# A change to a kernel

A Trainium2 kernel in raw Bass. Each change is traced through the code before it is run; then its result is given, and at the end why.

## The inputs

From the reference program:

~~~python
kernel_name = 'mk_early_fusion_embed_d1_tok_img512_r4_985651'
~~~

The reference program's inputs, by name, type and shape:

~~~text
x: float32 [4, 512, 64, 2]
x_txt: int32 [4, 77]
mask_BS_f1_0: float32 [4, 77]
L0_tok_w1: float32 [64, 8]
L0_tok_w2: float32 [64, 8]
L0_tok_w3: float32 [64, 64]
L0_tok_w4: float32 [64, 8]
L0_tok_w5: float32 [64, 8]
L0_tok_w6: float32 [64, 64]
L0_tok_w7: float32 [64, 8]
L0_tok_w8: float32 [64, 8]
L0_tok_w9: float32 [64, 64]
L0_tok_w10: float32 [64, 8]
L0_tok_w11: float32 [64, 8]
L0_tok_w12: float32 [64, 64]
L0_tok_alpha: float32 [1]
L0_tok_gamma: float32 [1]
L0_txt_item_emb: float32 [100001, 128]
L0_txt_pos_emb: float32 [200, 128]
L0_txt_Wq: float32 [4, 128, 128]
L0_txt_bq: float32 [4, 128]
L0_txt_Wk: float32 [4, 128, 128]
L0_txt_bk: float32 [4, 128]
L0_txt_Wv: float32 [4, 128, 128]
L0_txt_bv: float32 [4, 128]
L0_txt_Wo: float32 [4, 128, 128]
L0_txt_bo: float32 [4, 128]
L0_txt_ln1_g: float32 [4, 128]
L0_txt_ln1_b: float32 [4, 128]
L0_txt_ln2_g: float32 [4, 128]
L0_txt_ln2_b: float32 [4, 128]
L0_txt_W1: float32 [4, 128, 512]
L0_txt_b1: float32 [4, 512]
L0_txt_W2: float32 [4, 512, 128]
L0_txt_b2: float32 [4, 128]
L0_txt_lnf_g: float32 [128]
L0_txt_lnf_b: float32 [128]
L0_attn_W_q: float32 [128, 128]
L0_attn_W_k: float32 [128, 128]
L0_attn_W_v: float32 [512, 128]
L0_attn_W_out: float32 [128, 512]
L0_ffn_ln_g: float32 [128]
L0_ffn_ln_b: float32 [128]
L0_ffn_Wq: float32 [128, 128]
L0_ffn_Wk: float32 [128, 128]
L0_ffn_Wv: float32 [128, 128]
L0_ffn_Wo: float32 [128, 128]
L0_ffn_qn_g: float32 [64]
L0_ffn_kn_g: float32 [64]
L0_ffn_gate_W: float32 [128, 8]
L0_ffn_gate_b: float32 [8]
L0_ffn_W1: float32 [8, 128, 512]
L0_ffn_b1: float32 [8, 512]
L0_ffn_W2: float32 [8, 512, 128]
L0_ffn_b2: float32 [8, 128]
~~~

## The kernel

This version passes the check below. Parts that the changes do not touch are left out, as marked.

~~~python
from contextlib import ExitStack
import concourse.bass as bass
from concourse import mybir
F32 = mybir.dt.float32
F32R = mybir.dt.float32r
BF16 = mybir.dt.bfloat16
I32 = mybir.dt.int32
U32 = mybir.dt.uint32
ALU = mybir.AluOpType
ACT = mybir.ActivationFunctionType
AX = mybir.AxisListType
P = 128
BATCH, TOK, CH = 4, 512, 64
TXT = 77
D = 2 * CH
TT = TOK // P
TILES = TT + 1
T = TOK + TXT
ROWS = [P] * TT + [TXT]
NEG = -1.0e30
DQ = CH // 8
UNITS = 4 * TT
# ... lines 23 to 27 left out
FH, FD = 2, 64
# ... lines 29 to 43 left out
def fusion_kernel(nc, A, out):
    ctx = ExitStack()
    with ctx:
# ... lines 47 to 62 left out
        ident = sb("ident", [P, P])
# ... lines 64 to 69 left out
        hhalf = sb("hhalf", [P, FH])
# ... lines 71 to 75 left out
        qkg = sb("qkg", [P, FH])
# ... lines 77 to 125 left out
        xT = sb1("xT", [P, TOK])
# ... lines 127 to 132 left out
        nmax = sb1("nmax", [P, UNITS])
        psum_e = sb1("psum_e", [P, UNITS])
        rsum = sb1("rsum", [P, UNITS])
# ... lines 136 to 189 left out
        lqbd = sb2("lqbd", [P, 2, 2, P])
        la = sb2("la", [P, 2, LH, P])
        lo = sb2("lo", [P, 2, 4, P])
        lsbd = sb2("lsbd", [P, 2, LH * LV])
        linear_part.close()
        w2_h = sb("w2_h", [P, E * EK, D], F32R)
        w2_l = sb("w2_l", [P, E * EK, D], F32R)
        attention_part = ExitStack()
        def sb3(name, shape, dt=F32):
            return attention_part.enter_context(nc.sbuf_tensor(name, shape, dt))
        BANK_LQ, BANK_LTXT, BANK_LK, BANK_LV = 0, 1, 2, 3
        COL_LK, COL_LQ = P, 2 * P
        TILE_ORDER = [3, 4, 2, 1, 0]
        FU = 2 * FH * TILES
        kv = sb3("kv", [P, 2, TILES, 2 * D])
        sq = sb3("sq", [P, 2, TILES, D])
        ss = sb3("ss", [P, 2, TILES, FH])
        ssr = sb3("ssr", [P, 2, TILES, FH])
        sqT = sb3("sqT", [P, 2, TP])
        ssq = sb3("ssq", [P, 2, TILES, FH])
        rq = sb3("rq", [P, 2, TILES, FH])
        fq = sb3("fq", [P, 2, FH, T])
# ... lines 212 to 218 stand in the diff
        frs = sb3("frs", [P, FU])
        foT = sb3("foT", [P, 2, T])
        attention_part.close()
        hid = sb("hid", [P, 4, TOK])
        hid_h = sb("hid_h", [P, 2, EK, TOK], F32R)
        hid_l = sb("hid_l", [P, 2, EK, TOK], F32R)
        gated = sb("gated", [P, 2, TOK])
        acc = sb("acc", [P, TOK])
        gimg_d = nc.dram_tensor("gimg_d", (E * BATCH * TT, P), F32).ap()
        gtxt_d = nc.dram_tensor("gtxt_d", (E * len(TXT_ROWS), P), F32).ap()
        gimg_rows = gimg_d.rearrange("(e t) p -> e (t p)", e=E)
        gtxt_rows = gtxt_d.rearrange("(e t) p -> e (t p)", e=E)
        ps = ctx.enter_context(nc.psum_tensor("ps", [P, 8, 512], F32))
        psf = ps[:, :, :].rearrange("p b n -> p (b n)")
        def banks(first, width, rows_=P):
            return psf[0:rows_, first * 512:first * 512 + width]
        S = {}
        for n in ("""const_pool x_loaded qk_weights qk_repeated qk_high params txt_ids txt_embed params_later setup_psum setup_done
                  proj_full xT_ready q_ready k_ready va_ready vb_ready
                  score_full max_ready prob_ready probT_full probT_ready batch_done oT_ready out_full out_done
                  wq_loaded wk_loaded wv_loaded wo_loaded w1_loaded w2_loaded
                  tx_stat tx_rstd tx_resid tx_norm tx_normT tx_hT tx_k tx_q tx_v tx_kbd tx_qs tx_vs
                  tx_score tx_shift tx_exp tx_pt tx_pT tx_pv tx_ctx tx_ct tx_cT tx_o
                  tx_f1 tx_g tx_f2 seq_tok
                  block_params l_weights e_loaded e_high e_split l_wT l_wT_done
                  stat_tok stat_h
# ... lines 245 to 251 stand in the diff
        gate_in = [sem(f"gate_in{e}") for e in range(E)]
        AT_NORM1, AT_TURN1, AT_PROJECT = 1, 2, 3
        AT_SCORES = [4, 5, 6, 7]
        AT_TURN = [5, 6, 7, 8]
        AT_VALUES = [6, 7, 8, 9]
        AT_CTX_TURN, AT_OUT, AT_NORM2, AT_TURN2, AT_UP, AT_DOWN = 10, 11, 12, 15, 16, 17
        AT_SPLIT = 14
        BATCHES = UNITS // 4
        AT_BATCH_VALUES = [[5, 6, 7, 8], [10, 10, 11, 11], [13, 13, 14, 14], [17, 17, 17, 17]]
# ... lines 261 to 267 stand in the diff
        BANK_TX = 4
        BANK_TV, BANK_TQ, BANK_TK = 5, 6, 7
        BANK_TY, BANK_TPT, BANK_TC = 5, 6, 7
        BANKS_UP = [5, 6, 7, 4]
        def unit(n):
            batch, m = divmod(n, 4)
            return 2 * (batch // 2) + m % 2, 2 * (batch % 2) + m // 2
        block = ctx.enter_context(nc.Block())
        def nth(turn, per_turn, k):
            return turn * per_turn + k
        def add_bias(pool, rows_, l):
            pool.tensor_tensor(tx_res[:, :, :], tx[:, :, :],
                               rows_[:, bass.ds(l, 1), :].broadcast_to([TXT, BATCH, D]), ALU.add).then_inc(S["tx_resid"], 1)
        @block.sync
        def _(sp):
            tokw = [("w1", 0, 0), ("w4", 0, 1), ("w7", 1, 2), ("w10", 1, 3)]
            tokk = [("w2", 0, 0), ("w5", 1, 1), ("w8", 1, 2), ("w11", 0, 3)]
            tokv = [("w3", 0, 0), ("w6", 1, 1), ("w9", 1, 2), ("w12", 0, 3)]
            sp.dma_start(x_in[:, :, :], A["x"][0].rearrange("(t p) c s -> p t (c s)", p=P)).then_inc(S["x_loaded"], 16)
            sp.dma_start(tok_idx[:, :], A["x_txt"].rearrange("b s -> s b"), allow_slow_non_contiguous=True).then_inc(S["txt_ids"], 16)
            sp.wait_ge(S["const_pool"], 1)
# ... lines 289 to 343 left out
            for h in range(FH):
                load("l_weights", vrow_f[VEC["qn"]:VEC["qn"] + 1, h * FD:(h + 1) * FD], A["L0_ffn_qn_g"].unsqueeze(0))
                load("l_weights", vrow_f[VEC["kn"]:VEC["kn"] + 1, h * FD:(h + 1) * FD], A["L0_ffn_kn_g"].unsqueeze(0))
# ... lines 347 to 386 left out
        def _(pool):
            pool.memset(w_qk_in[:, :, :, :], 0.0)
            pool.memset(w_tv[:, :], 0.0)
            pool.memset(ident[:, :], 0.0)
            pool.drain().then_inc(S["const_pool"], 1)
            pool.affine_select(out=ident[:, :], in_=ident[:, :], compare_op=ALU.not_equal, fill=1.0,
# ... lines 393 to 477 left out
            deviations(slice(TT, TILES_ALL, TILES), BATCH)
            for s in range(2):
                linear_input(s * TILES + TT).then_inc(S["la_norm_txt"], 1)
            for p in range(PAIRS):
                for i in range(TILES):
                    for s in range(2):
# ... lines 484 to 489 left out
                        r = ROWS[i]
# ... lines 491 to 525 left out
            for p in range(PAIRS):
                ten = lambda buffer: buffer[:, 0:FH * TILES].rearrange("p (t h) -> p t h", h=FH)
# ... lines 528 to 541 left out
                for k in range(EK):
                    part = slice((p * EK + k) * EK, (p * EK + k + 1) * EK)
# ... lines 544 to 547 left out
                for s in range(2):
                    pool.wait_ge(S["y_high"], nth(p, 2, s + 1))
                    for cols in (bass.ds((2 * p + s) * TOK, TOK), bass.ds(BATCH * TOK + (2 * p + s) * TXT, TXT)):
                        op = pool.tensor_tensor(y_l[:, cols], y_all[:, cols], y_h[:, cols].bitcast(F32), ALU.subtract)
                    op.then_inc(S["y_split"], 1)
        @block.tensor
        def _(pe):
            def transpose(dst, src, rows_in):
                return pe.transpose(dst, src, ident[0:rows_in, 0:rows_in])
# ... lines 557 to 560 left out
                mm.then_inc(S["proj_full"], 1)
            def tok_project_qk(b):
                pe.wait_ge(S["xT_ready"], nth(b, 1, 1))
                for k, bank in enumerate((BANK_Q, BANK_K)):
                    pe.matmul(ps[:, bank, :], w_qk[:, k, :, :].rearrange("p a r -> p (a r)"), xT[:, :], start=True, stop=True).then_inc(S["proj_full"], 1)
            def tok_project_v(b):
                for half in range(2):
                    if half == 1:
                        pe.wait_ge(S["out_done"], nth(b, BATCHES, 1))
                    for t in range(2):
                        tile_ = 2 * half + t
                        mm = pe.matmul(ps[:, BANK_V + half, t * 256:(t + 1) * 256], xT[:, tile_ * P:(tile_ + 1) * P],
                                       w_tv[:, :], start=True, stop=True)
                    mm.then_inc(S["proj_full"], 1)
            def tok_scores(b, n):
                a, i = unit(n)
                if n == 0:
                    pe.wait_ge(S["q_ready"], nth(b, 1, 1))
                    pe.wait_ge(S["k_ready"], nth(b, 1, 1))
                if n >= 2:
                    pe.wait_ge(S["prob_ready"], nth(b, UNITS, n - 1))
                rows_ = slice(32 * a, 32 * a + 3 * DQ)
                pe.matmul(ps[:, BANK_S + n % 2, :], qT[rows_, i * P:(i + 1) * P], kT[rows_, :], start=True, stop=True).then_inc(S["score_full"], 1)
            def tok_turn(b, n):
                pe.wait_ge(S["prob_ready"], nth(b, UNITS, n + 1))
                if n == 0:
                    pe.wait_ge(S["va_ready"], nth(b, 1, 1))
                    pe.wait_ge(S["vb_ready"], nth(b, 1, 1))
                else:
                    pe.wait_ge(S["probT_ready"], nth(b, UNITS, n))
                for j in range(TT):
                    mm = transpose(ps[:, BANK_T, j * P:(j + 1) * P], prob[:, n % 2, j * P:(j + 1) * P], P)
                mm.then_inc(S["probT_full"], 1)
            def tok_batch_values(b, k, j):
                if j == 0:
                    pe.wait_ge(S["probT_ready"], nth(b, UNITS, 4 * k + 4))
                    pe.wait_ge(S["out_done"], nth(b, BATCHES, k + 1))
                for h in range(2):
                    a = 2 * (k // 2) + h
                    mm = pe.matmul(ps[h * CH:(h + 1) * CH, BANK_O, 0:2 * P], v_tok[:, j, a * CH:(a + 1) * CH], probT[:, k % 2, h, j, :],
                                   start=(j == 0), stop=(j == TT - 1))
                if j == TT - 1:
                    mm.then_inc(S["batch_done"], 1)
            def tok_turn_back(b, k):
                pe.wait_ge(S["oT_ready"], nth(b, BATCHES, k + 1))
                for i in range(2):
                    mm = transpose(ps[:, BANK_O, (2 + i) * P:(3 + i) * P], oT[:, i * P:(i + 1) * P], P)
                mm.then_inc(S["out_full"], 1)
            def keep_warm(n):
                for _ in range(WARM.get(n, 0)):
                    pe.matmul(ps[:, BANK_WARM, :], ident[:, :], xT[:, :], start=True, stop=True)
            def txt_turn_norm(l, k):
                pe.wait_ge(S["tx_norm"], nth(l, 2, k))
                for b in range(BATCH):
                    mm = transpose(ps[:, BANK_TX, b * TXT:(b + 1) * TXT], tx_n[:, b, :], TXT)
                mm.then_inc(S["tx_normT"], 1)
            def txt_project(l):
                pe.wait_ge(S["tx_hT"], nth(l, 2, 1))
                pe.wait_ge(S["wk_loaded"], nth(l, 16, 16))
                pe.matmul(ps[:, BANK_TK, 0:SEQ4], w_k[:, :], hT[:, :], start=True, stop=True).then_inc(S["tx_k"], 1)
                pe.wait_ge(S["wq_loaded"], nth(l, 16, 16))
                pe.matmul(ps[:, BANK_TQ, 0:SEQ4], w_q[:, :], hT[:, :], start=True, stop=True).then_inc(S["tx_q"], 1)
                pe.wait_ge(S["wv_loaded"], nth(l, 16, 16))
                for b in range(BATCH):
                    mm = pe.matmul(ps[0:TXT, BANK_TV, b * D:(b + 1) * D], hT[:, b * TXT:(b + 1) * TXT], w_v[:, :], start=True, stop=True)
                mm.then_inc(S["tx_v"], 1)
            def txt_scores(l, b):
                if b == 0:
                    pe.wait_ge(S["tx_qs"], nth(l, 1, 1))
                    pe.wait_ge(S["tx_vs"], nth(l, 1, 1))
                else:
                    pe.wait_ge(S["tx_shift"], nth(l, BATCH, b))
                pe.wait_ge(S["tx_kbd"], nth(l, BATCH, b + 1))
                for g in range(2):
                    pe.matmul(ps[0:TXT, BANK_TX + g, 0:HALF], tqT[:, b * TXT:(b + 1) * TXT],
                              kbd[:, b, g * HALF:(g + 1) * HALF], start=True, stop=False)
# ... lines 637 to 662 left out
                mm.then_inc(S["tx_ct"], 1)
            def txt_out(l):
                pe.wait_ge(S["tx_cT"], nth(l, 1, 1))
                pe.wait_ge(S["wo_loaded"], nth(l, 16, 16))
                for b in range(BATCH):
                    mm = pe.matmul(ps[0:TXT, BANK_TY, b * D:(b + 1) * D], cT[:, b * TXT:(b + 1) * TXT], w_o[:, :], start=True, stop=True)
                mm.then_inc(S["tx_o"], 1)
            def txt_up(l):
                pe.wait_ge(S["tx_hT"], nth(l, 2, 2))
                pe.wait_ge(S["w1_loaded"], nth(l, 16, 16))
                for j in range(KT):
                    pe.matmul(ps[:, BANKS_UP[j], 0:SEQ4], w_1[:, j * P:(j + 1) * P], hT[:, :], start=True, stop=True).then_inc(S["tx_f1"], 1)
            def txt_down(l):
                pe.wait_ge(S["tx_g"], nth(l, KT, KT))
                pe.wait_ge(S["w2_loaded"], nth(l, 16, 16))
                for b in range(BATCH):
                    for j in range(KT):
                        mm = pe.matmul(ps[0:TXT, BANK_TY, b * D:(b + 1) * D], gact[:, j, b * TXT:(b + 1) * TXT],
                                       w_2[:, j, :], start=(j == 0), stop=(j == KT - 1))
                mm.then_inc(S["tx_f2"], 1)
            def first_loop_turn(t, last=False):
                tok_project_v(t)
                for n in range(UNITS + 2):
                    if n < UNITS:
                        tok_scores(t, n)
                    keep_warm(n)
                    if n == AT_TURN1:
                        txt_turn_norm(t, 1)
                    if n == AT_PROJECT:
                        txt_project(t)
                    if n in AT_VALUES:
                        txt_values(t, AT_VALUES.index(n))
                    if n in AT_SCORES:
                        txt_scores(t, AT_SCORES.index(n))
                    if n in AT_TURN:
                        txt_turn_probs(t, AT_TURN.index(n), 0)
                    if n == AT_CTX_TURN:
                        txt_turn_ctx(t)
                    if n == AT_OUT:
                        txt_out(t)
                    if n == UNITS and not last:
                        tok_turn_x(t + 1)
                    if n == UNITS and last:
                        pe.wait_ge(S["l_weights"], 16 * (4 + 4 + 2 * FH))
                        for k in range(4):
                            mm = transpose(ps[:, BANK_XT, k * P:(k + 1) * P], w_lraw[:, k, :], P)
                        mm.then_inc(S["l_wT"], 1)
                    if n == AT_TURN2:
                        txt_turn_norm(t, 2)
                    if 1 <= n <= UNITS:
                        tok_turn(t, n - 1)
                    if n == UNITS + 1 and not last:
                        tok_project_qk(t + 1)
                    if n == UNITS + 1 and last:
# ... lines 717 to 728 left out
                    if n in AT_BATCH_BACK:
                        tok_turn_back(t, AT_BATCH_BACK.index(n))
                    if n in AT_TURN:
                        txt_turn_probs(t, AT_TURN.index(n), 1)
# ... lines 733 to 753 left out
            def turn_linear(p, s, tiles):
                for i in tiles:
                    r = ROWS[i]
# ... lines 757 to 759 left out
            def turn_tiles(s):
                for i in range(TILES):
                    r = ROWS[i]
# ... lines 763 to 766 left out
            PAIR_ROWS = P // 4
            def la_scores(p, s, i):
                r = ROWS[i]
# ... lines 770 to 772 left out
                for g in range(4):
                    rows_ = slice(g * PAIR_ROWS, (g + 1) * PAIR_ROWS)
                    mm = pe.matmul(ps[0:r, BA + g, 0:2 * r], lk[rows_, s, i * P:i * P + r],
                                   lqbd[rows_, s, :, 0:r], start=True, stop=True)
                mm.then_inc(S["la_at"], 1)
            def la_outputs(p, s, i):
                r = ROWS[i]
                bank = BO + s
                if i >= 1:
                    pe.wait_ge(S["la_sbd"], nth(p, 2 * TT, 2 * (i - 1) + s + 1))
                    pe.wait_ge(S["seq_tile"], nth(p, 2 * TILES, 2 * (i - 1) + s + 1))
                    for g in range(4):
                        pe.matmul(ps[:, bank, g * r:(g + 1) * r], lsbd[:, s, g * P:(g + 1) * P], lq[:, s, i * P:i * P + r],
                                  start=(g == 0), stop=False, skip_group_check=True)
                pe.wait_ge(S["la_masked"], nth(p, 2 * TILES, 2 * i + s + 1))
                for h in range(LH):
                    p0, g = LV * (h % 2), h // 2
                    mm = pe.matmul(ps[p0:p0 + LV, bank, g * r:(g + 1) * r], lv[0:r, s, i, h * LV:(h + 1) * LV],
                                   la[0:r, s, h, 0:r], start=(i == 0 and h < 2), stop=True, skip_group_check=True)
                mm.then_inc(S["la_ot"], 1)
            def la_state(p, s, i):
                if i >= 1:
                    pe.wait_ge(S["la_sbd"], nth(p, 2 * TT, 2 * (i - 1) + s + 1))
                for g in range(4):
                    rows_ = slice(g * PAIR_ROWS, (g + 1) * PAIR_ROWS)
                    mm = pe.matmul(ps[rows_, BS + s, 0:2 * LV], lktok[:, s, i, rows_], lv[:, s, i, 2 * g * LV:2 * (g + 1) * LV],
                                   start=(i == 0), stop=(i == TT - 1), skip_group_check=True)
                mm.then_inc(S["la_state"], 1)
            def la_project(p, s, i):
                r = ROWS[i]
# ... lines 803 to 807 left out
            for p in range(PAIRS):
# ... lines 809 to 840 left out
                def spread(dst, s, i):
                    r = ROWS[i]
# ... lines 843 to 884 left out
                            la_state(p, s, i)
                for s in range(2):
                    la_project(p, s, TT)
            pe.wait_ge(S["lin_free"], BATCH + 2)
            pe.wait_ge(S["block_params"], 16 * (6 + E))
            units = [(i, h, s) for i in TILE_ORDER for h in range(FH) for s in range(2)]
            def fa_scores(p, n):
                i, h, s = units[n]
                r, width = ROWS[i], min((i + 1) * P, T)
                if n >= 2:
                    pe.wait_ge(S["fa_exp"], nth(p, FU, n - 1))
                else:
                    pe.wait_ge(S["fa_qT"], nth(p, 2 * FH, FH * (s + 1)))
                    pe.wait_ge(S["fa_kT"], nth(p, 2, s + 1))
                    pe.wait_ge(S["fa_ssq_sb"], nth(p, 2, s + 1))
                lhsT = fq[:, s, h, i * P:i * P + r]
                for c, w in ((0, min(width, 512)), (512, width - 512)):
                    if w > 0:
                        pe.matmul(ps[0:r, 4 * s + c // 512, 0:w], lhsT, fk[:, s, c:c + w],
                                  start=True, stop=False, skip_group_check=True)
                c0 = 4 * s * 512 + i * P
# ... lines 906 to 912 stand in the diff
                pe.wait_ge(S["fa_pn"], nth(p, FU, n + 1))
                if n >= 2:
                    wait_pT(p, n - 2)
                for j in range(i + 1):
# ... lines 917 to 934 stand in the diff
                    pe.wait_ge(S["y_done"], nth(p, 2, s + 1))
                    pe.wait_ge(S["fa_xn"], nth(p, 2, s + 1))
                    turn_tiles(s).then_inc(S["fa_xT"], 1)
                for s in range(2):
                    pe.wait_ge(S["fa_hT"], nth(p, 2, s + 1))
                    for i in range(TILES):
                        if i >= 2:
                            pe.wait_ge(S["fa_kv_sb"], nth(p, 2 * TILES, s * TILES + i - 1))
                        pe.matmul(ps[:, 4 * s + 2 + i % 2, 0:2 * D], sT[:, s, i * P:(i + 1) * P], w_fqkv[:, D:3 * D],
                                  start=True, stop=True).then_inc(S["fa_kv"], 1)
                    wide(4 * s, w_fqkv[:, 0:D], sT[:, s, :], TP).then_inc(S["fa_q"], 1)
                for s in range(2):
                    pe.wait_ge(S["fa_sqT"], nth(p, 2, s + 1))
                    for i in range(TILES):
                        mm = pe.matmul(ps[:, 4 * s + 1, 2 * P + FH * i:2 * P + FH * (i + 1)], sqT[:, s, i * P:(i + 1) * P], hhalf[:, :],
                                       start=True, stop=True)
                    mm.then_inc(S["fa_ssq"], 1)
                for s in range(2):
                    pe.wait_ge(S["fa_norm"], nth(p, 2, s + 1))
                    for i in range(TILES):
                        r = ROWS[i]
                        c0 = (4 * s + 2) * 512 + i * P
                        mm = transpose(psf[:, c0:c0 + r], kv[0:r, s, i, 0:D], r)
                    mm.then_inc(S["fa_T"], 1)
                for n in range(FU + 3):
                    if n < FU:
# ... lines 961 to 968 stand in the diff
            pe.wait_ge(S["y_done"], BATCH + 2)
            pe.wait_ge(S["e_split"], BATCH)
            for j, r in enumerate([P] * (BATCH * TT) + TXT_ROWS):
                mm = pe.matmul(ps[0:r, 7, j * E:(j + 1) * E], y_all[:, j * P:j * P + r], w_gate[:, :], start=True, stop=True)
            mm.then_inc(S["g_ps"], 1)
            pe.wait_ge(S["y_split"], BATCH)
            pe.wait_ge(S["w2_split"], PAIRS)
            def turn_gates():
                pe.wait_ge(S["g_ready"], 1)
                transpose(ps[:, 6, 0:P], gate_img[:, :, :].rearrange("p e t -> p (e t)"), P)
                transpose(ps[0:E * len(TXT_ROWS), 6, P:2 * P], gate_txt[:, :, :].rearrange("p e t -> p (e t)"), P).then_inc(S["g_turned"], 1)
            def experts(c, rows, cols, first=False):
                width = sum(rows)
                def up(e):
                    for f in range(EK):
                        n = e * EK + f
                        if n >= 4:
                            pe.wait_ge(S["up_done"], nth(c, E * EK, n - 3))
                        for k, (w, y) in enumerate(((w1_h, y_h), (w1_h, y_l), (w1_l, y_h))):
                            mm = pe.matmul(ps[:, n % 4, 0:width], w[:, e, f * P:(f + 1) * P], y[:, cols], start=(k == 0), stop=(k == 2))
                        mm.then_inc(S["up"], 1)
# ... lines 990 to 1012 left out
            experts(0, [P] * TT, slice(0, TOK), first=True)
            with pe.Fori(1, BATCH) as c:
                experts(c, [P] * TT, bass.ds(c * TOK, TOK))
            experts(BATCH, TXT_ROWS, slice(BATCH * TOK, POS))
            turn_back(BATCH, TXT_ROWS)
        @block.vector
        def _(dve):
# ... lines 1020 to 1033 left out
            def tok_max(b, n):
                dve.wait_ge(S["score_full"], nth(b, UNITS, n + 1))
                dve.tensor_reduce(nmax[:, n:n + 1], ps[:, n % 2, :], AX.X, ALU.max, negate=True).then_inc(S["max_ready"], 1)
            def tok_out(b, k):
                s, i0, units_ = k // 2, 2 * (k % 2), slice(4 * k, 4 * k + 4)
                dve.wait_ge(S["prob_ready"], nth(b, UNITS, 4 * k + 4))
# ... lines 1040 to 1106 left out
            def first_loop_turn(t, last=False):
                for n in range(UNITS + 2):
                    if 2 <= n < UNITS:
# ... lines 1110 to 1121 left out
                    if n in AT_VALUES:
                        txt_context(t, AT_VALUES.index(n))
                    if n in AT_SCORES:
                        txt_shift(t, AT_SCORES.index(n))
# ... lines 1126 to 1133 left out
                    if n == UNITS + 1 and not last:
                        tok_queries_keys(t + 1)
                    if n in AT_BATCH_OUT:
                        tok_out(t, AT_BATCH_OUT.index(n))
                    if AT_NORM2 <= n < AT_NORM2 + 2:
                        normalise_part(t, 2, n - AT_NORM2)
                    if n == UNITS + 1:
# ... lines 1141 to 1160 left out
            for part in range(3):
                cols = slice(part * DQ, (part + 1) * DQ)
# ... lines 1163 to 1169 left out
            dve.tensor_reduce(hhalf[:, :], hmask[:, :].rearrange("p (h j) -> p h j", h=FH), AX.X, ALU.add)
# ... lines 1171 to 1197 left out
            def la_cols(text):
                return slice(TOK, T) if text else slice(0, TOK)
# ... lines 1200 to 1242 left out
            def la_mask(p, s, i):
                r = ROWS[i]
# ... lines 1245 to 1254 left out
            def la_residual(p, s, i):
                r = ROWS[i]
# ... lines 1257 to 1320 left out
            for h in range(FH):
                rows_ = slice(h * FD, (h + 1) * FD)
                dve.scalar_tensor_tensor(qkg[rows_, h:h + 1], vcol_f[rows_, VEC["qn"]:VEC["qn"] + 1], FD ** 0.5,
                                         vcol_f[rows_, VEC["kn"]:VEC["kn"] + 1], ALU.mult, ALU.mult)
            dve.drain()
            units = [(i, h, s) for i in TILE_ORDER for h in range(FH) for s in range(2)]
            def rowmax(p, n):
                i, h, s = units[n]
                r, width = ROWS[i], min((i + 1) * P, T)
                dve.wait_ge(S["fa_s"], nth(p, FU, n + 1))
                dve.tensor_reduce(fnm[0:r, n:n + 1], banks(4 * s, width, r), AX.X, ALU.max, negate=True)
                dve.drain()
                if n < 2:
                    dve.wait_ge(S["fa_rq"], nth(p, 2, s + 1))
                dve.tensor_tensor(fnb[0:r, n:n + 1], fnm[0:r, n:n + 1], rq[0:r, s, i, h:h + 1], ALU.mult).then_inc(S["fa_max"], 1)
            def scale(p, n):
                i, h, s = units[n]
                r, width = ROWS[i], min((i + 1) * P, T)
                dve.wait_ge(S["fa_exp"], nth(p, FU, n + 1))
                dve.reciprocal(frs[0:r, n:n + 1], fsum[0:r, n:n + 1])
                dve.drain()
# ... lines 1342 to 1358 stand in the diff
                    dve.tensor_scalar(sT[:, s, 0:T], banks(4 * s, T), vcol_f[:, VEC["fg"]:VEC["fg"] + 1],
                                      vcol_f[:, VEC["fc"]:VEC["fc"] + 1], ALU.mult, ALU.add).then_inc(S["fa_hT"], 1)
                def lengths(s):
                    for i in range(TILES):
                        dve.wait_ge(S["fa_kv_sb"], nth(p, 2 * TILES, s * TILES + i + 1))
                        dve.tensor_tensor(sq[:, s, i, :], kv[:, s, i, 0:D], kv[:, s, i, 0:D], ALU.mult)
                    dve.drain()
                    dve.tensor_reduce(ss[:, s, :, :], sq[:, s, :, :].rearrange("p t (h d) -> p t h d", d=FD), AX.X, ALU.add).then_inc(S["fa_ss"], 1)
                def head_queries(s):
                    dve.wait_ge(S["fa_q"], nth(p, 2, s + 1))
                    for h in range(FH):
                        dve.tensor_scalar(fq[:, s, h, :], banks(4 * s, T), qkg[:, h:h + 1], None, ALU.mult).then_inc(S["fa_qT"], 1)
                for s in range(2):
                    lengths(s)
                    head_queries(s)
                for s in range(2):
                    dve.wait_ge(S["fa_rs"], nth(p, 2, s + 1))
                    k4 = kv[:, s, :, 0:D].rearrange("p t (h d) -> p t h d", d=FD)
                    dve.tensor_tensor(k4, k4, ssr[:, s, :, :].unsqueeze(3).broadcast_to([P, TILES, FH, FD]), ALU.mult).then_inc(S["fa_norm"], 1)
                for s in range(2):
# ... lines 1379 to 1391 stand in the diff
                        op = dve.tensor_copy(y_h[:, cols], y_all[:, cols])
                    op.then_inc(S["y_high"], 1)
            dve.memset(lg[:, :, :], 0.0)
            dve.wait_ge(S["g_ps"], 1)
            dve.drain()
            for rows_, t0, t1 in ((P, 0, GT - 1), (TXT_ROWS[-1], GT - 1, GT)):
                dve.tensor_tensor(lg[0:rows_, t0:t1, :], ps[0:rows_, 7, t0 * E:t1 * E].rearrange("p (t e) -> p t e", e=E),
                                  gb_r[0:rows_, :].unsqueeze(1).broadcast_to([rows_, t1 - t0, E]), ALU.add)
            dve.drain()
            dve.tensor_reduce(lgm[:, :], lg[:, :, :], AX.X, ALU.max, negate=True)
            dve.drain()
            dve.tensor_tensor(lg[:, :, :], lg[:, :, :], lgm[:, :].unsqueeze(2).broadcast_to([P, GT, E]), ALU.add).then_inc(S["g_shift"], 1)
            dve.wait_ge(S["g_exp"], 1)
            dve.tensor_reduce(lgm[:, :], lg[:, :, :], AX.X, ALU.add)
            dve.drain()
            dve.reciprocal(lgm[:, :], lgm[:, :])
            dve.drain()
            for part, t0, t1 in ((gate_img, 0, BATCH * TT), (gate_txt, BATCH * TT, GT)):
                op = dve.tensor_tensor(part[:, :, :].rearrange("p e t -> p t e"), lg[:, t0:t1, :],
                                       lgm[:, t0:t1].unsqueeze(2).broadcast_to([P, t1 - t0, E]), ALU.mult)
            op.then_inc(S["g_ready"], 1)
# ... lines 1413 to 1474 left out
        def _(act):
            def tok_exp(b, n):
                act.wait_ge(S["max_ready"], nth(b, UNITS, n + 1))
                if n >= 2:
                    act.wait_ge(S["probT_full"], nth(b, UNITS, n - 1))
                act.activation(prob[:, n % 2, :], ps[:, n % 2, :], ACT.Exp, bias=nmax[:, n:n + 1],
                               accum_out=psum_e[:, n:n + 1]).then_inc(S["prob_ready"], 1)
            def tok_probT(b, n):
                act.wait_ge(S["probT_full"], nth(b, UNITS, n + 1))
# ... lines 1484 to 1487 left out
                act.activation(probT[:, k % 2, m % 2, :, i * P:(i + 1) * P], ps[:, BANK_T, :].rearrange("p (j t) -> p j t", j=TT),
                               ACT.Copy).then_inc(S["probT_ready"], 1)
            def tok_oT(b, k):
                act.wait_ge(S["batch_done"], nth(b, BATCHES, k + 3))
                act.activation(oT[:, :], ps[:, BANK_O, 0:2 * P], ACT.Copy).then_inc(S["oT_ready"], 1)
# ... lines 1493 to 1495 left out
            def txt_pT(l, b, g):
                act.wait_ge(S["tx_pt"], nth(l, 2 * BATCH, 2 * b + g + 1))
                act.activation(tpT[:, b, g * HALF:(g + 1) * HALF], ps[0:TXT, BANK_TPT, 0:HALF], ACT.Copy).then_inc(S["tx_pT"], 1)
# ... lines 1499 to 1503 left out
            def tok_xT(b):
                act.wait_ge(S["proj_full"], nth(b, 5, 1))
                act.activation(xT[:, :], ps[:, BANK_XT, :], ACT.Copy).then_inc(S["xT_ready"], 1)
            def tok_high(b):
                for k, (high, bank) in enumerate(((q_high, BANK_Q), (k_high, BANK_K))):
                    act.wait_ge(S["proj_full"], nth(b, 5, k + 2))
                    act.activation(high[:, :], ps[:, bank, :], ACT.Copy).then_inc(S["qk_high"], 1)
            def first_loop_turn(t, last=False):
                act.wait_ge(S["proj_full"], nth(t, 5, 4))
                act.activation(v_tok[:, 0:2, :], ps[:, BANK_V, :], ACT.Copy).then_inc(S["va_ready"], 1)
                act.wait_ge(S["proj_full"], nth(t, 5, 5))
                act.activation(v_tok[:, 2:4, :], ps[:, BANK_V + 1, :], ACT.Copy).then_inc(S["vb_ready"], 1)
                for n in range(UNITS + 2):
                    if n < UNITS:
# ... lines 1518 to 1521 left out
                    if n in AT_BATCH_BACK:
                        tok_oT(t, AT_BATCH_BACK.index(n))
                    if n in AT_TURN:
                        txt_pT(t, AT_TURN.index(n), 0)
                    if n == AT_CTX_TURN:
                        act.wait_ge(S["tx_ct"], nth(t, 1, 1))
                        act.activation(cT[:, :], ps[:, BANK_TX, 0:SEQ4], ACT.Copy).then_inc(S["tx_cT"], 1)
                    if n == UNITS and not last:
                        tok_xT(t + 1)
                    if n == UNITS and last:
                        act.wait_ge(S["l_wT"], 1)
                        act.activation(w_lT[:, 0:4 * P], ps[:, BANK_XT, :], ACT.Copy).then_inc(S["l_wT_done"], 1)
                    if 1 <= n <= UNITS:
                        tok_probT(t, n - 1)
                    if n in AT_TURN:
                        txt_pT(t, AT_TURN.index(n), 1)
                    if n in AT_SCORES:
                        txt_exp(t, AT_SCORES.index(n))
                    if n == AT_UP:
                        txt_gelu(t)
                    if n == UNITS + 1 and not last:
                        tok_high(t + 1)
                    if n == UNITS + 1 and last:
                        act.wait_ge(S["l_wT"], 2)
                        act.activation(w_lT[:, 4 * P:6 * P], ps[:, BANK_Q, 0:2 * P], ACT.Copy)
                        act.activation(w_loT[:, 0:2, :], ps[:, BANK_Q, 2 * P:4 * P].rearrange("p (g n) -> p g n", g=2), ACT.Copy).then_inc(S["l_wT_done"], 1)
                        act.wait_ge(S["l_wT"], 3)
                        act.activation(w_loT[:, 2:4, :], ps[:, BANK_XT, 0:2 * P].rearrange("p (g n) -> p g n", g=2), ACT.Copy)
                        act.activation(vcol_f[:, :], ps[:, BANK_XT, 2 * P:2 * P + NVEC[1]], ACT.Copy).then_inc(S["l_wT_done"], 1)
# ... lines 1551 to 1557 left out
            with act.Fori(0, PAIRS) as p:
                for s in range(2):
                    act.wait_ge(S["la_normT"], nth(p, 4, s + 1))
                    act.activation(sT[:, s, 0:TOK], ps[:, 4 * s, :], ACT.Copy).then_inc(S["la_hT"], 1)
                def exps(s, text):
                    cols = slice(TOK, T) if text else slice(0, TOK)
# ... lines 1564 to 1566 left out
                def values(i):
                    for s in range(2):
                        act.wait_ge(S["la_vfull"], nth(p, 2 * TILES, 2 * i + s + 1))
                        act.activation(lv[:, s, i, :], ps[:, 4 * s + BANK_LV, :], ACT.Copy).then_inc(S["la_vdone"], 1)
                def keys(s):
                    act.wait_ge(S["la_ktps"], nth(p, 2, s + 1))
                    act.activation(lktok[:, s, :, :], ps[:, 4 * s + BANK_LK, :].rearrange("p (t d) -> p t d", t=TT), ACT.Copy).then_inc(S["la_ktok"], 1)
                exps(0, 0)
                for s in range(2):
                    act.wait_ge(S["la_normT"], nth(p, 4, s + 3))
                    act.activation(sT[:, s, TOK:T], ps[:, 4 * s + BANK_LTXT, 0:TXT], ACT.Copy).then_inc(S["la_hT"], 1)
# ... lines 1578 to 1580 left out
                exps(0, 1)
                exps(1, 1)
                keys(0)
                values(2)
                keys(1)
                values(3)
                values(4)
                for i in range(TILES):
                    for s in range(2):
                        r = ROWS[i]
                        act.wait_ge(S["la_ot"], nth(p, 2 * TILES, 2 * i + s + 1))
                        act.activation(lo[:, s, :, 0:r], ps[:, s, 0:4 * r].rearrange("p (g t) -> p g t", g=4), ACT.Copy).then_inc(S["la_lo"], 1)
            act.sem_inc(S["y_done"], 2)
            units = [(i, h, s) for i in TILE_ORDER for h in range(FH) for s in range(2)]
            def exp(p, n):
                i, h, s = units[n]
                r, width = ROWS[i], min((i + 1) * P, T)
                act.wait_ge(S["fa_max"], nth(p, FU, n + 1))
                if n >= 2:
                    act.wait_ge(S["fa_pn"], nth(p, FU, n - 1))
                act.activation(fp[0:r, s, 0:width], banks(4 * s, width, r), ACT.Exp, bias=fnb[0:r, n:n + 1], scale=rq[0:r, s, i, h:h + 1],
                               accum_out=fsum[0:r, n:n + 1]).then_inc(S["fa_exp"], 1)
# ... lines 1603 to 1625 stand in the diff
                        act.wait_ge(S["fa_kv"], nth(p, 2 * TILES, s * TILES + i + 1))
                        act.activation(kv[:, s, i, :], ps[:, 4 * s + 2 + i % 2, 0:2 * D], ACT.Copy).then_inc(S["fa_kv_sb"], 1)
                for s in range(2):
                    act.wait_ge(S["fa_qT"], nth(p, 2 * FH, FH * (s + 1)))
                    act.activation(sqT[:, s, :], banks(4 * s, TP), ACT.Square).then_inc(S["fa_sqT"], 1)
                for s in range(2):
                    act.wait_ge(S["fa_T"], nth(p, 2, s + 1))
                    act.activation(fk[:, s, :], banks(4 * s + 2, T), ACT.Copy).then_inc(S["fa_kT"], 1)
# ... lines 1634 to 1640 stand in the diff
                for s in range(2):
                    act.wait_ge(S["y_ps"], nth(p, 2, s + 1))
                    act.activation(y_all[:, bass.ds((2 * p + s) * TOK, TOK)], ps[:, 4 * s, :], ACT.Copy)
                    act.activation(y_all[:, bass.ds(BATCH * TOK + (2 * p + s) * TXT, TXT)], ps[:, 4 * s + 1, 0:TXT], ACT.Copy).then_inc(S["y_done"], 1)
            act.wait_ge(S["g_shift"], 1)
            act.activation(lg[:, :, :], lg[:, :, :], ACT.Exp).then_inc(S["g_exp"], 1)
            def experts(c, width):
                for n in range(E * EK):
                    e, f = divmod(n, EK)
                    act.wait_ge(S["up"], nth(c, E * EK, n + 1))
                    if n >= 4:
                        act.wait_ge(S["hid_split"], nth(c, E * EK, n - 3))
                    if f == 0 and e >= 2:
                        act.wait_ge(S["down"], nth(c, E, e - 1))
                    bias = vcol_f[:, VEC["eb"] + n:VEC["eb"] + n + 1]
                    op = act.activation(hid[:, n % 4, 0:width], ps[:, n % 4, 0:width], ACT.Gelu_apprx_tanh, bias=bias)
                    if f < EK - 1:
                        op = act.activation(hid_h[:, e % 2, f, 0:width], ps[:, n % 4, 0:width], ACT.Gelu_apprx_tanh, bias=bias)
                    op.then_inc(S["up_done"], 1)
            with act.Fori(0, BATCH) as c:
                experts(c, TOK)
            experts(BATCH, BATCH * TXT)
# ... lines 1663 to 1677 left out
~~~

## The check

Each version is built for the chip and then run in the instruction-level simulator with its race detector on. The run must end, and the outputs must be finite and agree with the reference within bounds. A version can fail by a data race, a semaphore race, a deadlock, NaN or inf, wrong values, a read of memory that it has not written, or a refusal by the build. The simulator fills memory that was never written with NaN and refuses most reads of bytes that still belong to an earlier tile. The race detector takes semaphore waits and drains, with what follows from them, as order. Queue order serves between TensorE's matmuls and transposes, except in the row-tile case below; on another engine it does not order a compute instruction's write after an earlier compute instruction's read, whatever the distance. It also counts as data races, when nothing orders them, two engines on one PSUM bank and 32-partition quadrant, reads included; two matmuls from different row tiles of one tiling mode into one bank and quadrant; and two Pool instructions in which different Q7 cores both read or both write the same 16 partitions, the cores being counted from each operand's start partition. A wait on an engine's compute instruction covers its earlier compute instructions. Most reads of SBUF or PSUM bytes last written under another tensor's name are refused, padding included.

## Change 1, to the kernel above

~~~diff
--- before.py
+++ after.py
@@ -212,7 +212,7 @@
         fk = sb3("fk", [P, 2, T])
         fp = sb3("fp", [P, 2, T])
         fpn = sb3("fpn", [P, 2, T])
-        fpT = sb3("fpT", [P, 2, 512])
+        fpT = sb3("fpT", [P, 2, FH, 512])
         fnm = sb3("fnm", [P, FU])
         fnb = sb3("fnb", [P, FU])
         fsum = sb3("fsum", [P, FU])
@@ -245,7 +245,7 @@
                   la_norm la_norm_txt la_normT la_hT la_qk la_min la_exp la_feat la_vfull la_vdone la_qz la_den la_rden la_rT la_q
                   la_ktps la_ktok la_qbd la_at la_masked la_ot la_lo la_state la_sbd la_y seq_tile lin_free
                   fa_xn fa_xT fa_hT fa_kv fa_kv_sb fa_q fa_sqT fa_ssq fa_ssq_sb fa_rq fa_ss fa_rs fa_norm fa_T fa_qT fa_kT fa_s fa_max fa_exp fa_pn
-                  fa_pt fa_pT_act fa_pT_dve fa_o fa_oT y_ps y_done y_high y_split
+                  fa_pt fa_pT_act fa_o fa_oT y_ps y_done y_high y_split
                   g_ps g_shift g_exp g_ready g_turned g_row g_kept txt_moved w2_split
                   up up_done hid_split down acc_used acc_done y_turned chunk_done stored""").split():
             S[n] = sem(n)
@@ -261,7 +261,7 @@
         AT_BATCH_BACK = [9, 12, 15]
         AT_BATCH_OUT = [9, 12, 15]
         BANK_WARM = 6
-        WARM = {1: 2, 2: 1}
+        WARM = {1: 2, 2: 1, 9: 1, 12: 1, 15: 1}
         HALF = HEADS * TXT // 2
         BANK_XT, BANK_Q, BANK_K, BANK_V = 0, 1, 0, 2
         BANK_S, BANK_T, BANK_O = 0, 2, 3
@@ -906,7 +906,7 @@
                 pe.matmul(psf[0:r, c0:c0 + r], identb[0:r, 0:r], causalb[0:r, 0:r],
                           start=False, stop=True, skip_group_check=True).then_inc(S["fa_s"], 1)
             def wait_pT(p, n):
-                pe.wait_ge(S["fa_pT_act" if n % 2 == 0 else "fa_pT_dve"], nth(p, FU // 2, n // 2 + 1))
+                pe.wait_ge(S["fa_pT_act"], nth(p, FU, n + 1))
             def fa_turn(p, n):
                 i, h, s = units[n]
                 r = ROWS[i]
@@ -917,18 +917,18 @@
                     c = ROWS[j]
                     mm = transpose(ps[0:c, 4 * s + 2, j * r:(j + 1) * r], fpn[0:r, s, j * P:j * P + c], r)
                 mm.then_inc(S["fa_pt"], 1)
-            def fa_values(p, n):
-                i, h, s = units[n]
+            def fa_values(p, k, s):
+                i = TILE_ORDER[k]
                 r = ROWS[i]
-                wait_pT(p, n)
-                k = TILE_ORDER.index(i)
-                if h == 0 and k >= 1:
+                wait_pT(p, 4 * k + 2 + s)
+                if k >= 1:
                     pe.wait_ge(S["fa_oT"], nth(p, 2 * TILES, 2 * (k - 1) + s + 1))
                 for j in range(i + 1):
                     c = ROWS[j]
-                    mm = pe.matmul(ps[:, 4 * s + 3, h * P:h * P + r],
-                                   kv[0:c, s, j, D:2 * D], fpT[0:c, s, j * r:(j + 1) * r],
-                                   start=(j == 0), stop=(j == i))
+                    for h in range(FH):
+                        rows_ = slice(h * FD, (h + 1) * FD)
+                        mm = pe.matmul(ps[rows_, 4 * s + 3, 0:r], kv[0:c, s, j, D + h * FD:D + (h + 1) * FD],
+                                       fpT[0:c, s, h, j * r:(j + 1) * r], start=(j == 0), stop=(j == i), skip_group_check=True)
                 mm.then_inc(S["fa_o"], 1)
             with pe.Fori(0, PAIRS) as p:
                 for s in range(2):
@@ -961,8 +961,8 @@
                         fa_scores(p, n)
                     if 2 <= n <= FU + 1:
                         fa_turn(p, n - 2)
-                    if n >= 3:
-                        fa_values(p, n - 3)
+                    if n >= 5 and (n - 5) % 4 < 2:
+                        fa_values(p, (n - 5) // 4, (n - 5) % 4)
                 for s in range(2):
                     pe.wait_ge(S["fa_oT"], nth(p, 2 * TILES, 2 * TT + s + 1))
                     wide(4 * s, w_fo[:, :], foT[:, s, :]).then_inc(S["y_ps"], 1)
@@ -1342,17 +1342,6 @@
                 if n >= 2:
                     dve.wait_ge(S["fa_pt"], nth(p, FU, n - 1))
                 dve.tensor_scalar(fpn[0:r, s, 0:width], fp[0:r, s, 0:width], frs[0:r, n:n + 1], None, ALU.mult).then_inc(S["fa_pn"], 1)
-            def copy_pT(p, n):
-                i, h, s = units[n]
-                r = ROWS[i]
-                dve.wait_ge(S["fa_pt"], nth(p, FU, n + 1))
-                if n >= 2:
-                    dve.wait_ge(S["fa_o"], nth(p, FU, n - 1))
-                if i < TT:
-                    dve.tensor_copy(fpT[:, s, 0:(i + 1) * r], ps[:, 4 * s + 2, 0:(i + 1) * r]).then_inc(S["fa_pT_dve"], 1)
-                else:
-                    dve.tensor_copy(fpT[:, s, 0:TT * r], ps[:, 4 * s + 2, 0:TT * r])
-                    dve.tensor_copy(fpT[0:r, s, TT * r:(TT + 1) * r], ps[0:r, 4 * s + 2, TT * r:(TT + 1) * r]).then_inc(S["fa_pT_dve"], 1)
             with dve.Fori(0, PAIRS) as p:
                 for s in range(2):
                     dve.wait_ge(S["fa_xT"], nth(p, 2, s + 1))
@@ -1379,13 +1368,11 @@
                     dve.wait_ge(S["fa_ssq"], nth(p, 2, s + 1))
                     dve.tensor_scalar(ssq[:, s, :, :], ps[:, 4 * s + 1, 2 * P:2 * P + FH * TILES].rearrange("p (t h) -> p t h", h=FH),
                                       1e-12, None, ALU.add).then_inc(S["fa_ssq_sb"], 1)
-                for n in range(FU + 2):
+                for n in range(FU + 1):
                     if n < FU:
                         rowmax(p, n)
                     if 1 <= n <= FU:
                         scale(p, n - 1)
-                    if n >= 2 and (n - 2) % 2 == 1:
-                        copy_pT(p, n - 2)
                 for s in range(2):
                     dve.wait_ge(S["y_done"], nth(p, 2, s + 3))
                     for cols in (bass.ds((2 * p + s) * TOK, TOK), bass.ds(BATCH * TOK + (2 * p + s) * TXT, TXT)):
@@ -1603,23 +1590,21 @@
             def copy_pT(p, n):
                 i, h, s = units[n]
                 r = ROWS[i]
+                k = n // 4
                 act.wait_ge(S["fa_pt"], nth(p, FU, n + 1))
-                if n >= 2:
-                    act.wait_ge(S["fa_o"], nth(p, FU, n - 1))
+                if k >= 1:
+                    act.wait_ge(S["fa_o"], nth(p, 2 * TILES, 2 * (k - 1) + s + 1))
                 if i < TT:
-                    act.activation(fpT[:, s, 0:(i + 1) * r], ps[:, 4 * s + 2, 0:(i + 1) * r], ACT.Copy).then_inc(S["fa_pT_act"], 1)
+                    act.activation(fpT[:, s, h, 0:(i + 1) * r], ps[:, 4 * s + 2, 0:(i + 1) * r], ACT.Copy).then_inc(S["fa_pT_act"], 1)
                 else:
-                    act.activation(fpT[:, s, 0:TT * r], ps[:, 4 * s + 2, 0:TT * r], ACT.Copy)
-                    act.activation(fpT[0:r, s, TT * r:(TT + 1) * r], ps[0:r, 4 * s + 2, TT * r:(TT + 1) * r], ACT.Copy).then_inc(S["fa_pT_act"], 1)
+                    act.activation(fpT[:, s, h, 0:TT * r], ps[:, 4 * s + 2, 0:TT * r], ACT.Copy)
+                    act.activation(fpT[0:r, s, h, TT * r:(TT + 1) * r], ps[0:r, 4 * s + 2, TT * r:(TT + 1) * r], ACT.Copy).then_inc(S["fa_pT_act"], 1)
             def copy_oT(p, n):
                 i, h, s = units[n]
                 if h == FH - 1:
                     r = ROWS[i]
-                    act.wait_ge(S["fa_o"], nth(p, FU, n + 1))
-                    for k in range(FH):
-                        rows_ = slice(k * FD, (k + 1) * FD)
-                        op = act.activation(foT[rows_, s, i * P:i * P + r], ps[rows_, 4 * s + 3, k * P:k * P + r], ACT.Copy)
-                    op.then_inc(S["fa_oT"], 1)
+                    act.wait_ge(S["fa_o"], nth(p, 2 * TILES, 2 * (n // 4) + s + 1))
+                    act.activation(foT[:, s, i * P:i * P + r], ps[:, 4 * s + 3, 0:r], ACT.Copy).then_inc(S["fa_oT"], 1)
             with act.Fori(0, PAIRS) as p:
                 for s in range(2):
                     for i in range(TILES):
@@ -1634,7 +1619,7 @@
                 for n in range(FU + 4):
                     if n < FU:
                         exp(p, n)
-                    if 2 <= n < FU + 2 and (n - 2) % 2 == 0:
+                    if 2 <= n < FU + 2:
                         copy_pT(p, n - 2)
                     if n >= 4:
                         copy_oT(p, n - 4)
~~~

### Trace

**Step 1. The hunks in order.**
- `fpT` grows from `[P, 2, 512]` to `[P, 2, FH, 512]`, which adds 4096 bytes per partition; `fnm` to `foT` move up.
- Semaphore `fa_pT_dve` is dropped.
- `WARM` gains keys 9, 12 and 15: one `keep_warm` matmul each, writing `BANK_WARM = 6` and reading `ident` and `xT`.
- `wait_pT` counts every unit on `fa_pT_act`, FU per pair.
- `fa_values(p, k, s)` does both heads at once into partition halves of bank 4s+3, and `fa_o` becomes 10 per pair.
- The PE loop calls `fa_values` at n = 4k+5+s.
- DVE loses `copy_pT`, and its loop shrinks to FU+1.
- ACT `copy_pT` takes all units, and its waits on `fa_o` change. `copy_oT` becomes one copy of 128 partitions.
- The ACT loop calls `copy_pT` for every n in 2..21.

**Step 2. Space and names for `fpT`.** Attention and base totals depend on left-out declarations, so no sum can be formed; growth is 4 KiB. For the names that moved, `fnm`, `fnb`, `fsum` and `frs` are each written on rows 0:r before the same rows are read. `foT` gets columns i*P : i*P+r for all five tiles, 0..588, before `wide` reads T = 589 columns. `fpT` rows 0:77 of the text block are written, and `fpT[0:c, ...]` reads with c = 77. Nothing unwritten is read in the printed lines.

**Step 3. `fa_values` operands.** With h = 0 and 1, the output is `ps[0:64, 4s+3, 0:r]` and `ps[64:128, 4s+3, 0:r]`, the stationary is 64 columns of `kv`, and the moving operand is r columns of `fpT`. Does h = 1's `start` at j = 0 wipe head 0? The Trainium skill's PSUM page says the clear covers the bank times the quadrants written; quadrants 0-1 and 2-3 are disjoint, so head 0's bits survive. K is 128 or 77, starting at partition 0, so both heads use the same row tile. The column halves are legal start partitions.

Old head h wrote all D rows at columns h*P, and only rows of head h were copied. The new form computes just those rows, so the values agree. The single copy `foT[:, s, ...]` takes both halves.

**Step 4. Counts of the attention pipeline.** Unit n = 4k+2h+s.
- First trip: k=0, s=0 at PE n=5. `wait_pT(p, 2)` needs `fa_pT_act` 3, issued at ACT step 4 after unit 2's turn at PE step 4. It covers unit 0, head 0.
- Middle: k=2, s=1 at PE n=14. It waits for pT count 12, from ACT step 13, and `fa_oT` 4, from `copy_oT` of unit 7 at ACT step 11.
- Last: k=4, s=1 at n=22, the last value of `range(23)`. It waits for pT 20, from ACT step 21. `fa_o` reaches 10, which ACT step 23 awaits with n-4 = 19.

**Step 5. Can it lock?** ACT `copy_pT` of unit 4 at step 6 needs `fa_o` 1, given at PE step 5. PE step 5 needs exp of unit 3, the scale of unit 3 (DVE step 4) and pT 3 (ACT step 4). None of these sits behind ACT step 6. Unit 5 at ACT step 7 needs `fa_o` 2, from PE step 6. The pattern shifts by four without change, so no cycle appears.

**Step 6. Reuse.** The `fpT` write of tile k waits `fa_o` 2(k-1)+s+1, which is exactly `fa_values(k-1, s)`, its last reader. Bank 4s+2 is rewritten by turn n only after `wait_pT(p, n - 2)`. Bank 4s+3 is rewritten after `fa_oT`. At the pair boundary ACT has waited `fa_o` 10 and `y_ps`, so tile 0 of the next pair is safe. Before tile 0, bank 4s+3 held the end of the key transposes, whose copy is awaited through `fa_kT` in `fa_scores`. The DVE copy's removal strips waits on `fa_pt` and `fa_o`. `scale` still has `dve.wait_ge(S["fa_pt"], nth(p, FU, n - 1))` before rewriting `fpn`.

**Step 7. The added warm matmuls: who else uses bank 6?** `BANK_TV, BANK_TQ, BANK_TK = 5, 6, 7` and `BANK_TY, BANK_TPT, BANK_TC = 5, 6, 7`, and `BANKS_UP` includes 6. So bank 6 also holds the transposed text probabilities. ACT reads it in `txt_pT`: `act.activation(tpT[:, b, g * HALF:...], ps[0:TXT, BANK_TPT, 0:HALF], ACT.Copy)`.

`AT_TURN = [5, 6, 7, 8]`. At PE n=8, `txt_turn_probs(t, 3, 0)` and later `txt_turn_probs(t, 3, 1)` are issued, the second near the end of the trip. ACT performs `txt_pT(t, 3, 1)` in its own n=8 trip, after `tok_probT(t, 7)`.

**Step 8. Is `keep_warm(9)` ordered after that copy?** PE trip 9 starts with `tok_scores(t, 9)`, which waits `prob_ready` nth(b, 16, 8). That is exp of unit 7, normally in ACT trip 7, ahead of the trip 8 copy. Next comes `keep_warm(n)`, which has no wait and writes `ps[:, BANK_WARM, :]`: all 512 columns, all four quadrants. The PE wait naturally tied to the copy is in `txt_values(t, 3)`, since `AT_VALUES[3]` = 9, and that call stands below `keep_warm`.

In trip 8, `tok_turn(t, 7)` waits `prob_ready` 8 and `probT_ready` 7, both before ACT's last `txt_pT`. The printed `tok_batch_values` waits only at j = 0, and trip 8 has j = 3 for batch 0. Lines 733 to 753 and the body of `txt_turn_probs` are left out. Any wait inside the latter before its transposes could cover only the previous copy, (3, 0).

So the read by ACT of bank 6, quadrants 0 to 2, and the PE write are unordered in every turn. If PE is first, the fourth batch's second half of `tpT` receives warm-up products.

**Step 9. Keys 12 and 15, and `xT`.** By n=12, `txt_values` for batch 3 has been issued, and it must consume `tpT`, so bank 6 is idle; the up projection returns to it only at n=16. The reads of `xT` precede `tok_turn_x(t + 1)` on PE, and ACT's rewrite waits `proj_full` from it, which closes that side. Keys 1 and 2 come before the text projection and are unchanged.

**Step 10. Weighing.** The attention rewrite holds in counts, banks and values. The warm matmul at n=9 is not separated from ACT's copy of the last text turn in the same bank. The detector judges order and not timing, so this should be reported in the first loop, before the attention phase is reached. Wrong values would be only a consequence. The remaining doubt is a wait in the left-out lines at the end of trip 8. The forecast is a data race on PSUM bank 6.

Verdict before the run: it fails with a data race (chance of passing: 8 in 100).

### Result

The version failed with a data race.

~~~text
PsumBankConflict: PSUM bank conflict (core 0): Activation READ(ps) and the earlier PE WRITE(ps) both use PSUM bank 6, partitions 0-31, and nothing orders them: the earlier instruction is PE instruction #147 and engine Activation is only synchronized with PE instructions through #145.
Prior Instruction I-886 :  PE Matmult out=[dt.float32@ps_set+3072:[[4096, 128], [1, 512]]] in=[dt.float32@xT_set:[[512, 128], [1, 512]], dt.float32@ident_set:[[128, 128], [1, 128]]] start_tensor_calc=True stop_tensor_calc=True tile_size=(128, 128) tile_position=(0, 0) 
Current Instruction I-5401 : ACT Activation wait:S[tx_pt]>=R[Activation_tmp_5398] out=[dt.float32@tpT_set+2156:[[2464, 77], [1, 308]]] in=[dt.float32@ps_set+3072:[[4096, 77], [1, 308]], 0, 1, 0] func=ActivationFunctionType.Copy  update:S[tx_pT]++1
~~~

## Trying a fix

Step 8 found this. PE #147 is `keep_warm(9)` writing bank 6; tpT offset 2156 = 3*616 + 308 identifies ACT's `txt_pT(t, 3, 1)`, synchronized through PE #145 only. Key 9 must run once `txt_values(t, 3)` stands ahead of it, so trip 10.

~~~diff
--- before.py
+++ after.py
@@ -262,5 +262,5 @@
         AT_BATCH_OUT = [9, 12, 15]
         BANK_WARM = 6
-        WARM = {1: 2, 2: 1, 9: 1, 12: 1, 15: 1}
+        WARM = {1: 2, 2: 1, 10: 1, 12: 1, 15: 1}
         HALF = HEADS * TXT // 2
         BANK_XT, BANK_Q, BANK_K, BANK_V = 0, 1, 0, 2
~~~

In trip 10 the warm matmul follows `txt_values(t, 3)`, whose left-out body likely waits for all of `tpT`, and precedes the up projection at 16. Three added matmuls remain and no count changes. Keys 12 and 15 rest on the same wait. The main risk is a fault in the attention rewrite, which this race may have hidden; its counts and bank reuse hold when recounted, so passing is likely. Chance of passing: 87 in 100.

The patched version passed the check.

The run confirms that the trip-10 placement is ordered after the last text copy, and that keys 12 and 15 and the attention rewrite pass; the patched version was not run on a chip. The patch cures the fault and gives up only the warm matmul's place in trip 9. "Key 9 must run" later is too strong: a `tx_pT` wait before `keep_warm(9)` is another place to mend. The wait in `txt_values` was guessed from left-out lines.

## Why change 1 failed

The rule that decides is in the message and the Trainium skill's PSUM page: two engines in one bank and quadrant need order, which a shared queue position in two loops does not give. Before the change, keys 1 and 2 ran before `txt_project` at n = 3 began using bank 6 in that turn. A chip is exposed too: overlap raises `PSUM_COLLISION` and corrupts reads, and an early write replaces the probabilities (not run).

The trace in hindsight. The forecast was right, by the real cause, and step 8 decided it. The attention counts recompute: fpT growth 4096 bytes, waits 3, 12 and 20 on `fa_pT_act`, last `fa_o` 10. Steps 8 and 9 leaned on left-out lines: the bodies of `txt_turn_probs` and `txt_values`, and lines 733 to 753. The first result settles that no hidden wait orders the pair at n = 9. The pass of the patched version, which keeps the attention rewrite, supports steps 2 to 6, and its keys 12 and 15, still in bank 6, support step 9.

To carry over. When dummy matmuls are added at new points of a pipelined loop, list every name that shares their PSUM bank, and check at each new point that the TensorE queue has already waited, directly or through another engine's waits, for every other engine's outstanding access to the quadrants of that bank that the dummy writes.
